# A change to a kernel

A Trainium2 kernel in raw Bass. Each change is traced through the code before it is run; then its result is given, and at the end why.

## The inputs

From the reference program:

~~~python
kernel_name = 'mk_early_fusion_d1_tok_img768_r4_a2e494'
~~~

The reference program's inputs, by name, type and shape:

~~~text
x: float32 [64, 1, 96, 96]
txt: float32 [64, 128, 192]
L0_tok_W: float32 [192, 256]
L0_attn_ln_g: float32 [192]
L0_attn_ln_b: float32 [192]
L0_attn_W_qkv: float32 [192, 576]
L0_attn_b_qkv: float32 [576]
L0_attn_qn_g: float32 [16]
L0_attn_qn_b: float32 [16]
L0_attn_kn_g: float32 [16]
L0_attn_kn_b: float32 [16]
L0_attn_W_proj: float32 [192, 192]
L0_attn_b_proj: float32 [192]
L0_ffn_gumbel_weights: float32 [3]
L0_ffn_n1l_g: float32 [192]
L0_ffn_n1l_b: float32 [192]
L0_ffn_n1s_g: float32 [192]
L0_ffn_n1s_b: float32 [192]
L0_ffn_w_qkv: float32 [192, 576]
L0_ffn_w_proj: float32 [192, 192]
L0_ffn_b_proj: float32 [192]
L0_ffn_n2l_g: float32 [192]
L0_ffn_n2l_b: float32 [192]
L0_ffn_n2s_g: float32 [192]
L0_ffn_n2s_b: float32 [192]
L0_ffn_w_fc1: float32 [192, 768]
L0_ffn_b_fc1: float32 [768]
L0_ffn_w_fc2: float32 [768, 192]
L0_ffn_b_fc2: float32 [192]
~~~

## The kernel

This version passes the check below. Parts that the changes do not touch are left out, as marked.

~~~python
from contextlib import ExitStack
import concourse.bass as bass
from concourse import mybir
F32 = mybir.dt.float32
F16 = mybir.dt.float16
ALU = mybir.AluOpType
ACT = mybir.ActivationFunctionType
AX_X = mybir.AxisListType.X
BATCH = 64
IMG = 36
TXT = 128
SEQ = IMG + TXT
D = 192
H = 12
HD = D // H
PK = 256
HID = 4 * D
EPS = 1e-5
PAIRS = BATCH // 2
LARGE = PAIRS // 2
KEEP = (D, D // 2, D // 3)
P = 128
C = 3
IMG_AT = (0, 64)
IMG_END = 64 + IMG
KT = D // 2
LO = D - P
BLK = 64
NPT = H // 2
HG = 3
NHG = H // HG
TILES = C * NHG
WS = 64.0
SCALE = HD ** -0.5
NHT = HID // P
def heads_of(g):
    h = 2 * HG * (g // 2) + g % 2
    return slice(h, h + 2 * HG - 1, 2)
def at(n, per, k):
    if isinstance(n, int):
        return n * per + k
    j, off = n
    return j * (2 * per) + (off * per + k)
def later(n, k):
    return not isinstance(n, int) or n >= k
def build(nc, a):
    ctx = ExitStack()
    with ctx:
        def sb(name, shape, dt=F32):
            return ctx.enter_context(nc.sbuf_tensor(name, shape, dt))
        def sem(name):
            return ctx.enter_context(nc.semaphore(name))
        def sems(name):
            return [sem(f"{name}{i}") for i in range(2)]
        h1_dram = nc.dram_tensor("h1_scratch", [PAIRS, P, C * D], F32, kind="Internal").ap()
        x2_dram = nc.dram_tensor("x2_scratch", [PAIRS, P, C * D], F32, kind="Internal").ap()
        bank = [ctx.enter_context(nc.psum_tensor(f"bank{i}", [P, 512], F32)) for i in range(8)]
        SM = [bank[0], bank[1]]
        SE = [bank[2], bank[3]]
        TP = [bank[4], bank[5]]
        G0, G1 = bank[6], bank[7]
        QK_BANK = (G0, G1, G0)
        V_BANK = ((G1, 0), (G1, D), (G0, 0))
        O_BANK = (SE[0], SE[1], SE[0])
        Y_BANK = ((SE[1], 0), (SE[1], D), (SE[0], 0))
        def half(b):
            return b[:, :].bitcast(F16)
        def item(b):
            return half(TP[b])[:, 0:NPT * SEQ].rearrange("p (t s) -> p t s", t=NPT)
# ... lines 70 to 74 left out
        w_qkv = {k: sb(f"w_qkv_{k}", [P, 4, 3 * D], F16) for k in ("A", "L", "S")}
        w_prj = {k: sb(f"w_prj_{k}", [P, 4, D], F16) for k in ("A", "L", "S")}
        w_fc1 = {k: sb(f"w_fc1_{k}", [P, 4, HID], F16) for k in ("L", "S")}
        w_fc2 = [sb(f"w_fc2_{i}", [P, NHT, k]) for i, k in enumerate((D,) + KEEP)]
        b_qkv = {k: sb(f"b_qkv_{k}", [P, 3 * D]) for k in ("A", "L", "S")}
        b_prj = {k: sb(f"b_prj_{k}", [P, D]) for k in ("A", "L", "S")}
        b_fc1 = sb("b_fc1", [P, 4, NHT])
        b_fc2 = {k: sb(f"b_fc2_{k}", [P, D]) for k in ("L", "S")}
        gains = sb("gains", [P, 2, D])
# ... lines 84 to 93 left out
        xn = sb("xn", [P, C, D])
        xs = sb("xs", [P, C, 3 * P], F16)
        xt = sb("xt", [P, C, 3, P], F16)
        resx = [sb(f"resx{i}", [P, C, D]) for i in range(2)]
        resb = [sb(f"resb{i}", [P, C, D]) for i in range(2)]
        qk = sb("qk", [P, 2, C, D])
# ... lines 100 to 106 left out
        kT = [sb(f"kT{i}", [P, NPT, 2 * SEQ], F16) for i in range(2)]
        v1 = [sb(f"v1_{i}", [P, C, H, 32]) for i in range(2)]
# ... lines 109 to 112 left out
        on = sb("on", [P, C, D])
        os_ = sb("os_", [P, C, 3 * P], F16)
# ... lines 115 to 132 left out
        s_idm = sem("identity_cleared")
# ... lines 134 to 141 left out
        s_xhi, s_xlo, s_xtpe, s_xt = sem("x_hi"), sem("x_lo"), sem("x_transposed"), sem("xT_ready")
        s_qkmm, s_qk, s_vmm, s_v = sem("qk_multiplied"), sem("qk_copied"), sem("v_multiplied"), sem("v_copied")
# ... lines 144 to 146 left out
        s_qhi, s_khi, s_qlo, s_klo, s_mz = sem("q_hi"), sem("k_hi"), sem("q_lo"), sem("k_lo"), sem("shift_cleared")
        s_ktpe, s_kt, s_qtpe, s_qt = sem("k_transposed"), sem("kT_ready"), sem("q_transposed"), sem("qT_ready")
# ... lines 149 to 152 left out
        s_otpe, s_ot = sem("pv_multiplied"), sem("oT_copied")
        s_onpe, s_rden, s_on = sem("o_transposed"), sem("denominators"), sem("o_normed")
        s_ohi, s_olo, s_oupe, s_ou = sem("o_hi"), sem("o_lo"), sem("ou_transposed"), sem("ou_ready")
# ... lines 156 to 164 left out
        UNITS = 2 * PAIRS
# ... lines 166 to 169 left out
        def run_steps(eng, step):
            n = -2
            while n <= UNITS:
                kinds = [kind(n + i) for i in (-1, 0, 1, 2)]
                end = n
                while [kind(end + i) for i in (-1, 0, 1, 2)] == kinds:
                    end += 1
                pairs = (end - n) // 2
                if n < 2 or n % 2 or pairs < 2:
                    step(n, n % 2, *kinds)
                    n += 1
                else:
                    with eng.Fori(n // 2, n // 2 + pairs) as j:
                        for u in range(2):
                            step((j, u), u, *kinds)
                    n += 2 * pairs
        def plus(n, k):
            return n + k if isinstance(n, int) else (n[0], n[1] + k)
        def pair_of(n, k):
            base = 0 if k == "A" else PAIRS
            return n - base if isinstance(n, int) else n[0] * 2 + (n[1] - base)
# ... lines 191 to 201 left out
        def at_parity(n, per):
            return per * (n // 2 + 1) if isinstance(n, int) else n[0] * per + per * (n[1] // 2 + 1)
        def hin_count(n):
            return 16 * (n // 2 + 1 - PAIRS // 2) if isinstance(n, int) else \
                n[0] * 16 + 16 * (n[1] // 2 + 1 - PAIRS // 2)
        def resx_count(n):
            return at(n, C, C - C * PAIRS)
        def mlp_at(m, k, per, c):
            return at(m, per, c) if k == "L" else at(m, 3 * per, c - 2 * per * LARGE)
        def branch_parity(m, k, br):
            off = m if isinstance(m, int) else m[1]
            return (off if k == "L" else off + br) % 2
# ... lines 214 to 216 left out
            def load(dst, src):
                sp.dma_start(dst, src).then_inc(s_w, 16)
# ... lines 219 to 242 left out
            def index(p):
                return p if isinstance(p, int) else sp.snap(p)
# ... lines 245 to 263 left out
            def step(n, u, ko, kb, kf, kp):
                if kp:
                    load_unit(plus(n, 2), u, kp)
                if ko:
                    store_unit(plus(n, -1), 1 - u, ko)
# ... lines 269 to 294 left out
        def _(pool):
# ... lines 296 to 298 left out
            for m in (idf, idh):
                nc.gpsimd.affine_select(out=m[:, :], in_=m[:, :], compare_op=ALU.not_equal, fill=1.0, base=0,
                                        pattern=[[-1, P]], channel_multiplier=1).then_inc(s_cst, 1)
            nc.gpsimd.memset(ones[:, :], 1.0).then_inc(s_cst, 1)
            nc.gpsimd.memset(neghalf[:, :], -0.5).then_inc(s_cst, 1)
            nc.gpsimd.memset(zeros[:, :], 0.0)
            for t in hin:
# ... lines 306 to 309 left out
            nc.gpsimd.memset(ks[:, :, :], 0.0)
            for t in v1:
                nc.gpsimd.memset(t[:, :, :, :], 0.0)
            nc.gpsimd.memset(ve[:, 0, 0:1], 0.0).then_inc(s_idm, 1)
            pool.wait_ge(s_idm, 3)
            nc.gpsimd.memset(ks[:, :, 2 * HD:2 * HD + 2], 1.0)
            for t in v1:
                last = nc.gpsimd.memset(t[:, :, :, HD:HD + 1], 1.0)
            last.then_inc(s_zero, 1)
            pool.wait_ge(s_zero, 1)
            def power(n):
                pool.wait_ge(s_ve, at(n, 2, 2))
                nc.gpsimd.tensor_tensor(rstd[:, :, :], ve[:, :, :],
                                        neghalf[:, 0:2 * C].rearrange("p (a c) -> p a c", a=2),
                                        ALU.pow).then_inc(s_rstd, 1)
            def residual(n, u, k):
                pool.wait_ge(s_xn, at(n, C, C))
                if k == "A":
                    pool.wait_ge(s_tokin[u], at_parity(n, 32))
                    pool.wait_ge(s_toksb, at(n, 1, 1))
                else:
                    pool.wait_ge(s_resx, resx_count(n))
                if later(n, 2):
                    pool.wait_ge(s_y, at(plus(n, -2), C, C))
                nc.gpsimd.tensor_tensor(resb[u][:, :, :], (hin if k == "A" else resx)[u][:, :, :],
                                        b_prj[k][:, :].unsqueeze(1).to_broadcast([P, C, D]),
                                        ALU.add).then_inc(s_resb, 1)
            def gain(n, k):
                if k != "A":
                    return
                pool.wait_ge(s_sq, at(n, 1, 1))
                nc.gpsimd.tensor_tensor(qk[:, :, :, :], qk[:, :, :, :],
                                        gains[:, :, :].unsqueeze(2).to_broadcast([P, 2, C, D]),
                                        ALU.mult).then_inc(s_qkg, 1)
            def clear_shift(n):
                if later(n, 1):
                    pool.wait_ge(s_qmpe, at(plus(n, -1), 2, 2))
                zero = zeros[:, 0:1].unsqueeze(2).to_broadcast([P, C * H, 2])
                nc.gpsimd.tensor_tensor(qs[:, :, 2 * HD:2 * HD + 2], zero, zero, ALU.add).then_inc(s_mz, 1)
            def step(n, u, ko, kb, kf, kp):
                if kf:
                    gain(plus(n, 1), kf)
                    residual(plus(n, 1), 1 - u, kf)
                    clear_shift(plus(n, 1))
                if kp:
                    power(plus(n, 2))
            pool.wait_ge(s_wv, SETUP_STEPS)
            run_steps(pool, step)
            def mfront(m, u):
                pool.wait_ge(m_ve, at(m, 1, 1))
                nc.gpsimd.tensor_tensor(rstd[:, 0, :], ve[:, 0, :], neghalf[:, 0:C], ALU.pow).then_inc(m_rstd, 1)
            def mres(m, u, k):
                for s in (s_mx2, s_mh1):
                    pool.wait_ge(s[u], at_parity(m, 16))
                if later(m, 2):
                    pool.wait_ge(m_y, at(plus(m, -2), 3, 3))
                nc.gpsimd.tensor_tensor(resb[u][:, :, :], x2in[u][:, :, :], h1in[u][:, :, :],
                                        ALU.add).then_inc(m_r1, 1)
                pool.wait_ge(m_r1, at(m, 1, 1))
                nc.gpsimd.tensor_tensor(resb[u][:, :, :], resb[u][:, :, :],
                                        b_fc2[k][:, :].unsqueeze(1).to_broadcast([P, C, D]),
# ... lines 371 to 378 left out
        def _(act):
            def tok_copy(n, u, k):
                if k != "A":
                    return
                act.wait_ge(s_tokmm, at(n, 1, 1))
                if later(n, 2):
                    act.wait_ge(s_xn, at(plus(n, -2), C, C))
                    act.wait_ge(s_resb, at(plus(n, -2), 1, 1))
                nc.scalar.activation(hin[u][0:IMG_END, 2, :], G1[0:IMG_END, 0:D], ACT.Copy).then_inc(s_toksb, 1)
            def x_high(n):
                act.wait_ge(s_xn, at(n, C, C))
                if later(n, 1):
                    act.wait_ge(s_xtpe, at(plus(n, -1), 2, 2))
                nc.scalar.activation(xs[:, :, 0:D], xn[:, :, :], ACT.Copy).then_inc(s_xhi, 1)
            def rows_copy(n, dst, s_pe, s_done, i):
                c0, cn = ((0, 2), (2, 1))[i]
                if dst is xt and i == 0 and later(n, 1):
                    act.wait_ge(s_vmm, at(plus(n, -1), 2, 2))
                act.wait_ge(s_pe, at(n, 2, i + 1))
                nc.scalar.activation(dst[:, c0:c0 + cn, :, :].rearrange("p c t n -> p (c t n)"),
                                     half(TP[i])[:, 0:3 * cn * P], ACT.Copy).then_inc(s_done, 1)
            def qk_square(n, k):
                if k != "A":
                    return
                act.wait_ge(s_qk, at(n, C, C))
                nc.scalar.activation(sq[:, :, :, :], qk[:, :, :, :], ACT.Square).then_inc(s_sq, 1)
            def head_power(n, k):
                if k != "A":
                    return
                act.wait_ge(s_hve, at(n, 1, 1))
                nc.scalar.activation(hrstd[:, :], hvar[:, :], ACT.Ln).then_inc(s_hln, 1)
                act.wait_ge(s_hln, at(n, 1, 1))
                nc.scalar.activation(hrstd[:, :], hrstd[:, :], ACT.Exp, scale=-0.5).then_inc(s_hrstd, 1)
            def k_high(n, k):
                if k == "A":
                    act.wait_ge(s_qkb, at(n, 1, 1))
                else:
                    act.wait_ge(s_qk, at(n, C, C))
                if later(n, 1):
                    act.wait_ge(s_ktpe, at(plus(n, -1), 2, 2))
                src = qk[:, 1, :, :].rearrange("p c (h d) -> p (c h) d", h=H).unsqueeze(2)
                nc.scalar.activation(ks[:, :, 0:2 * HD].rearrange("p g (r d) -> p g r d", r=2),
                                     src.to_broadcast([P, C * H, 2, HD]), ACT.Copy).then_inc(s_khi, 1)
            def q_high(n):
                if later(n, 1):
                    act.wait_ge(s_qmpe, at(plus(n, -1), 2, 2))
                src = qk[:, 0, :, :].rearrange("p c (h d) -> p (c h) d", h=H).unsqueeze(2)
                dst = qs[:, :, :].rearrange("p g (r d) -> p g r d", d=HD)[:, :, 0:4:3, :]
                nc.scalar.activation(dst, src.to_broadcast([P, C * H, 2, HD]), ACT.Copy,
                                     scale=SCALE).then_inc(s_qhi, 1)
            def heads_copy(n, dst, s_pe, s_done):
                act.wait_ge(s_pe, at(n, 2, 2))
                nc.scalar.activation(dst[:, :, SEQ:2 * SEQ], item(1), ACT.Copy).then_inc(s_done, 1)
            def exps(n, tiles):
                for t in tiles:
                    c, g = divmod(t, NHG)
                    rows = P if c < 2 else IMG_END
                    act.wait_ge(s_st, at(n, TILES, t + 1))
                    if t == 0 and later(n, 1):
                        act.wait_ge(s_otpe, at(plus(n, -1), 2, 2))
                    nc.scalar.activation(probs[0:rows, c, heads_of(g), :],
                                         SE[t % 2][0:rows, 0:HG * SEQ].rearrange("p (h s) -> p h s", h=HG),
                                         ACT.Exp).then_inc(s_ex, 1)
            def o_copy(n):
                for b in range(2):
                    act.wait_ge(s_otpe, at(n, 2, b + 1))
                    if b == 0 and later(n, 1):
                        act.wait_ge(s_onpe, at(plus(n, -1), C, C))
                    o = SM[b][:, 0:3 * SEQ].rearrange("p (g s) -> p g s", g=3)
                    nc.scalar.activation(oT[:, :, b, :], o[:, :, 0:TXT], ACT.Copy).then_inc(s_ot, 1)
                    nc.scalar.activation(oT[:, :, 2, IMG_AT[b]:IMG_AT[b] + IMG], o[:, :, TXT:SEQ],
                                         ACT.Copy).then_inc(s_ot, 1)
            def o_high(n):
                act.wait_ge(s_on, at(n, C, C))
                if later(n, 1):
                    act.wait_ge(s_oupe, at(plus(n, -1), 2, 2))
                nc.scalar.activation(os_[:, :, 0:D], on[:, :, :], ACT.Copy).then_inc(s_ohi, 1)
            def step(n, u, ko, kb, kf, kp):
                prev, nx, n2, v = plus(n, -1), plus(n, 1), plus(n, 2), 1 - u
                if kp:
                    tok_copy(n2, u, kp)
                if kf:
                    qk_square(nx, kf)
                if ko:
                    o_high(prev)
                if kf:
                    head_power(nx, kf)
                if ko:
                    rows_copy(prev, ou, s_oupe, s_ou, 0)
                    rows_copy(prev, ou, s_oupe, s_ou, 1)
                if kb:
                    heads_copy(n, qT[u], s_qmpe, s_qm)
                    exps(n, range(0, 6))
                if kf:
                    k_high(nx, kf)
                if kb:
                    exps(n, range(6, 8))
                if kf:
                    q_high(nx)
                if kb:
                    exps(n, range(8, 10))
                if kf:
                    heads_copy(nx, kT[v], s_ktpe, s_kt)
                if kb:
                    exps(n, range(10, TILES))
                if kp:
                    x_high(n2)
                if kf:
                    heads_copy(nx, qT[v], s_qtpe, s_qt)
                if kb:
                    o_copy(n)
                if kp:
                    rows_copy(n2, xt, s_xtpe, s_xt, 0)
                    rows_copy(n2, xt, s_xtpe, s_xt, 1)
            act.wait_ge(s_wv, SETUP_STEPS)
            run_steps(act, step)
            def mfront(m, u):
                act.wait_ge(m_xn, at(m, C, C))
                if later(m, 1):
                    act.wait_ge(m_tpe, at(plus(m, -1), 2, 2))
                nc.scalar.activation(xs[:, :, 0:D], xn[:, :, :], ACT.Copy).then_inc(m_hi, 1)
            def gelus(m, k, branch, row):
# ... lines 501 to 516 left out
        def _(dve):
            steps = [0]
            def link(ins):
                ins.then_inc(s_wv, 1)
                steps[0] += 1
                dve.wait_ge(s_wv, steps[0])
            V = nc.vector
            dve.wait_ge(s_cst, 4)
            dve.wait_ge(s_w, 16 * SETUP_LOADS)
            def split(dst, raw):
                link(V.tensor_copy(dst[:, 0, :], raw[:, 0, :]))
                link(V.tensor_copy(dst[:, 2, :], raw[:, 1, :]))
                link(V.tensor_tensor(dst[:, 1, :], raw[:, 0, :], dst[:, 0, :], ALU.subtract))
                link(V.memset(dst[LO:P, 3, :], 0.0))
                link(V.tensor_tensor(dst[0:LO, 3, :], raw[0:LO, 1, :], dst[0:LO, 2, :], ALU.subtract))
# ... lines 532 to 539 left out
            for i, (k, raw, norm) in enumerate((("A", raw_qkv[0], 0), ("L", raw_qkv[1], 2), ("S", raw_qkv[1], 4))):
# ... lines 541 to 548 left out
                else:
                    for o, w, bk in ((0, 2 * D, G0), (2 * D, D, G1)):
                        link(V.tensor_copy(b_qkv[k][:, o:o + w], bk[:, 0:w]))
                for t in range(2):
                    link(V.tensor_scalar(scr[:, t, :], raw[:, t, :], bcol[:, norm, t:t + 1], WS,
                                         ALU.mult, ALU.mult))
                    if k == "A":
# ... lines 556 to 573 left out
            link(V.tensor_tensor(b_prj["S"][:, :], b_prj["L"][:, :], coef[:, :], ALU.mult))
            link(V.tensor_tensor(b_fc2["S"][:, :], b_fc2["L"][:, :], coef[:, :], ALU.mult))
# ... lines 576 to 602 left out
            def lows(n, src, dst, s_hi, s_lo):
                dve.wait_ge(s_hi, at(n, 1, 1))
                V.tensor_tensor(dst[:, :, D:2 * P], src[:, :, P:D], dst[:, :, P:D],
                                ALU.subtract).then_inc(s_lo, 1)
                V.tensor_tensor(dst[:, :, 2 * P:3 * P], src[:, :, 0:P], dst[:, :, 0:P],
                                ALU.subtract).then_inc(s_lo, 1)
            def x_stats(n, u, k):
                if k == "A":
                    dve.wait_ge(s_tokin[u], at_parity(n, 32))
                    dve.wait_ge(s_toksb, at(n, 1, 1))
                else:
                    dve.wait_ge(s_hin[u], hin_count(n))
                norm_stats(n, hin[u], s_stats, s_aggr, s_ve, ((1.0 + EPS, EPS * EPS), (1.0, EPS)))
            def x_norm(n, u, k):
                dve.wait_ge(s_rstd, at(n, 1, 1))
                if later(n, 1):
                    dve.wait_ge(s_xhi, at(plus(n, -1), 1, 1))
                for c in range(C):
                    V.tensor_scalar(xn[:, c, :], hin[u][:, c, :], mv[:, c, 0:1], rstd[:, 0, c:c + 1],
                                    ALU.subtract, ALU.mult).then_inc(s_xn, 1)
                if k != "A":
                    dve.wait_ge(s_resb, at(plus(n, -2), 1, 1))
                    for c in range(C):
                        V.tensor_scalar(resx[u][:, c, :], hin[u][:, c, :], mv[:, c, 0:1], rstd[:, 1, c:c + 1],
                                        ALU.subtract, ALU.mult).then_inc(s_resx, 1)
                dve.wait_ge(s_xn, at(n, C, C))
            def qk_copy(n, k, c):
                dve.wait_ge(s_qkmm, at(n, C, c + 1))
                if c == 0 and later(n, 1):
                    dve.wait_ge(s_qhi, at(plus(n, -1), 1, 1))
                V.scalar_tensor_tensor(out=qk[:, :, c, :],
                                       in0=QK_BANK[c][:, 0:2 * D].rearrange("p (a d) -> p a d", a=2),
                                       scalar=1.0 / WS,
                                       in1=b_qkv[k][:, 0:2 * D].rearrange("p (a d) -> p a d", a=2),
                                       op0=ALU.mult, op1=ALU.add).then_inc(s_qk, 1)
            def v_copy(n, u, k, chunks):
                for c in chunks:
                    bk, o = V_BANK[c]
                    dve.wait_ge(s_vmm, at(n, 2, 1 if c < 2 else 2))
                    if c == 0 and later(n, 2):
                        dve.wait_ge(s_otpe, at(plus(n, -2), 2, 2))
                    V.scalar_tensor_tensor(out=v1[u][:, c, :, 0:HD],
                                           in0=bk[:, o:o + D].rearrange("p (h d) -> p h d", h=H), scalar=1.0 / WS,
                                           in1=b_qkv[k][:, 2 * D:3 * D].rearrange("p (h d) -> p h d", h=H),
                                           op0=ALU.mult, op1=ALU.add).then_inc(s_v, 1)
            def head_variance(n, k):
                if k != "A":
                    return
                dve.wait_ge(s_sq, at(n, 1, 1))
                V.tensor_reduce(out=hvar[:, :], in_=sq[:, :, :, :].rearrange("p a c (h d) -> p (a c h) d", h=H),
                                op=ALU.add, axis=AX_X).then_inc(s_hvar, 1)
                dve.wait_ge(s_hvar, at(n, 1, 1))
                V.tensor_scalar(hvar[:, :], hvar[:, :], 1.0 / HD, EPS, ALU.mult, ALU.add).then_inc(s_hve, 1)
            def head_norm(n, k):
                if k != "A":
                    return
                heads = qk[:, :, :, :].rearrange("p a c (h d) -> p (a c h) d", h=H)
                dve.wait_ge(s_hrstd, at(n, 1, 1))
                V.scalar_tensor_tensor(out=newton[:, :], in0=hrstd[:, :], scalar=-0.5, in1=hrstd[:, :],
                                       op0=ALU.mult, op1=ALU.mult).then_inc(s_newton, 1)
                dve.wait_ge(s_newton, at(n, 3, 1))
                V.tensor_tensor(newton[:, :], newton[:, :], hvar[:, :], ALU.mult).then_inc(s_newton, 1)
                dve.wait_ge(s_newton, at(n, 3, 2))
                V.scalar_tensor_tensor(out=hrstd[:, :], in0=newton[:, :], scalar=1.5, in1=hrstd[:, :],
                                       op0=ALU.add, op1=ALU.mult).then_inc(s_newton, 1)
                dve.wait_ge(s_newton, at(n, 3, 3))
                dve.wait_ge(s_qkg, at(n, 1, 1))
                V.tensor_tensor(heads, heads, hrstd[:, :].unsqueeze(2).to_broadcast([P, 72, HD]),
                                ALU.mult).then_inc(s_qkn, 1)
                dve.wait_ge(s_qkn, at(n, 1, 1))
                V.tensor_tensor(qk[:, :, :, :], qk[:, :, :, :],
                                shifts[:, :, :].unsqueeze(2).to_broadcast([P, 2, C, D]),
                                ALU.add).then_inc(s_qkb, 1)
# ... lines 676 to 680 left out
            def q_low(n):
                dve.wait_ge(s_qhi, at(n, 1, 1))
                V.scalar_tensor_tensor(out=qs[:, :, HD:2 * HD],
                                       in0=qk[:, 0, :, :].rearrange("p c (h d) -> p (c h) d", h=H),
                                       scalar=SCALE, in1=qs[:, :, 0:HD], op0=ALU.mult,
                                       op1=ALU.subtract).then_inc(s_qlo, 1)
            def heads_copy(n, dst, s_pe, s_done):
                dve.wait_ge(s_pe, at(n, 2, 1))
                V.tensor_copy(dst[:, :, 0:SEQ], item(0)).then_inc(s_done, 1)
            def maxes(n, tiles):
                for t in tiles:
                    c, g = divmod(t, NHG)
                    rows = P if c < 2 else IMG_END
                    dve.wait_ge(s_sc, at(n, TILES, t + 1))
                    V.tensor_reduce(out=negmax[0:rows, c, heads_of(g)],
                                    in_=SM[t % 2][0:rows, 0:HG * SEQ].rearrange("p (h s) -> p h s", h=HG),
                                    op=ALU.max, axis=AX_X, negate=True).then_inc(s_mx, 1)
            def shift(n):
                dve.wait_ge(s_mx, at(n, TILES, TILES))
                nm = negmax[:, :, :].rearrange("p c h -> p (c h)")
                V.tensor_copy(qs[:, :, 2 * HD], nm).then_inc(s_mh, 1)
                dve.wait_ge(s_mh, at(n, 1, 1))
                V.tensor_tensor(qs[:, :, 2 * HD + 1], nm, qs[:, :, 2 * HD], ALU.subtract).then_inc(s_ml, 1)
            def o_norm(n, c):
                o = O_BANK[c][:, 0:3 * P].rearrange("p (h e) -> p h e", h=H)
                dve.wait_ge(s_onpe, at(n, C, c + 1))
                V.reciprocal(rden[:, c, :], o[:, :, HD]).then_inc(s_rden, 1)
                dve.wait_ge(s_rden, at(n, C, c + 1))
                if c == 0 and later(n, 1):
                    dve.wait_ge(s_ohi, at(plus(n, -1), 1, 1))
                V.tensor_tensor(on[:, c, :].rearrange("p (h d) -> p h d", h=H), o[:, :, 0:HD],
                                rden[:, c, :].unsqueeze(2).to_broadcast([P, H, HD]),
                                ALU.mult).then_inc(s_on, 1)
            def adds(n, u):
                dve.wait_ge(s_resb, at(n, 1, 1))
                if later(n, 2):
                    dve.wait_ge(s_stored[u], at_parity(plus(n, -2), 16))
                for c in range(C):
                    bk, o = Y_BANK[c]
                    dve.wait_ge(s_ype, at(n, 2, 1 if c < 2 else 2))
                    V.scalar_tensor_tensor(out=outb[u][:, c, :], in0=bk[:, o:o + D], scalar=1.0 / WS,
                                           in1=resb[u][:, c, :], op0=ALU.mult, op1=ALU.add).then_inc(s_y, 1)
            def step(n, u, ko, kb, kf, kp):
                prev, nx, n2, v = plus(n, -1), plus(n, 1), plus(n, 2), 1 - u
                if kb:
                    maxes(n, (0, 1))
                if kf:
                    qk_copy(nx, kf, 0)
                    qk_copy(nx, kf, 1)
                if ko:
                    o_norm(prev, 0)
                    o_norm(prev, 1)
                if kb:
                    maxes(n, (2, 3))
                if kf:
                    qk_copy(nx, kf, 2)
                if ko:
                    o_norm(prev, 2)
                if kb:
                    maxes(n, (4, 5))
                if kf:
                    head_variance(nx, kf)
                if ko:
                    dve.wait_ge(s_on, at(prev, C, C))
                    lows(prev, on, os_, s_ohi, s_olo)
                if kb:
                    maxes(n, (6, 7))
                    maxes(n, (8, 9))
                    maxes(n, (10, 11))
                    shift(n)
                if ko:
                    adds(prev, v)
                if kb:
                    heads_copy(n, qT[u], s_qmpe, s_qm)
                if kf:
                    head_norm(nx, kf)
                    v_copy(nx, v, kf, (0, 1))
                    v_copy(nx, v, kf, (2,))
                if kp:
                    x_stats(n2, u, kp)
                if kf:
                    k_low(nx)
                if kp:
                    x_norm(n2, u, kp)
                if kf:
                    q_low(nx)
                    heads_copy(nx, kT[v], s_ktpe, s_kt)
                if kp:
                    lows(n2, xn, xs, s_xhi, s_xlo)
                if kf:
                    heads_copy(nx, qT[v], s_qtpe, s_qt)
            dve.wait_ge(s_zero, 1)
            run_steps(dve, step)
            def mfront(m, u):
                dve.wait_ge(s_mx2[u], at_parity(m, 16))
                norm_stats(m, x2in[u], m_stats, m_aggr, m_ve, ((1.0, EPS),))
                dve.wait_ge(m_rstd, at(m, 1, 1))
                if later(m, 1):
                    dve.wait_ge(m_hi, at(plus(m, -1), 1, 1))
                for c in range(C):
                    V.tensor_scalar(xn[:, c, :], x2in[u][:, c, :], mv[:, c, 0:1], rstd[:, 0, c:c + 1],
                                    ALU.subtract, ALU.mult).then_inc(m_xn, 1)
                dve.wait_ge(m_xn, at(m, C, C))
                lows(m, xn, xs, m_hi, m_lo)
# ... lines 785 to 808 left out
        def _(pe):
# ... lines 810 to 813 left out
            for i, raw in enumerate((raw_qkv[0], raw_qkv[1], raw_qkv[1])):
# ... lines 815 to 818 left out
                last.then_inc(s_bmm, 1)
            pe.wait_ge(s_wv, AFTER_QKV)
            for row, (norm, rows) in enumerate(((7, D), (9, KEEP[0]), (9, KEEP[1]), (9, KEEP[2]))):
                for t in range(NHT):
# ... lines 823 to 826 left out
                    if rows > P:
                        last = mm(o, raw_fc1[0:LO, 1, t * P:(t + 1) * P], bcol[0:LO, norm, 1:2],
                                  start=False, stop=True)
            last.then_inc(s_bmm, 1)
            pe.wait_ge(s_wv, SETUP_STEPS)
            def split_product(out, lhs, w, cols):
                for i, (t, slot) in enumerate(((0, 0), (0, 1), (2, 0), (1, 2), (1, 3))):
                    last = mm(out, lhs[:, t, :], w[:, slot, cols], start=i == 0, stop=i == 4)
                return last
            def transposes_rows(src, s_inc, before):
                for i, chunks in enumerate(((0, 1), (2,))):
                    before(i)
                    for m, c in enumerate(chunks):
                        for t in range(3):
                            last = tr(half(TP[i])[:, (3 * m + t) * P:(3 * m + t + 1) * P],
                                      src[:, c, t * P:(t + 1) * P], idh[:, :])
                    last.then_inc(s_inc, 1)
            def transposes_heads(src, s_inc, before):
                for b in range(2):
                    before(b)
# ... lines 847 to 855 left out
            def tok(n, u, k):
                if k != "A":
                    return
                pe.wait_ge(s_tokin[u], at_parity(n, 32))
                if later(n, 1):
                    pe.wait_ge(s_qk, at(plus(n, -1), C, 2))
                for t in range(2):
                    last = mm(G1[0:IMG_END, 0:D], patches[u][:, t, :], tokw[:, t, :], start=t == 0, stop=t == 1)
                last.then_inc(s_tokmm, 1)
            def x_transposes(n):
                pe.wait_ge(s_xlo, at(n, 2, 2))
                def before(i):
                    if later(n, 1):
                        pe.wait_ge(s_qt, at(plus(n, -1), 2, 2))
                transposes_rows(xs, s_xtpe, before)
            def qk_product(n, k, c):
                if c == 0:
                    pe.wait_ge(s_xt, at(n, 2, 2))
                    if later(n, 1):
                        pe.wait_ge(s_v, at(plus(n, -1), C, C))
                elif c == 2:
                    pe.wait_ge(s_qk, at(n, C, 1))
                split_product(QK_BANK[c][:, 0:2 * D], xt[:, c, :, :], w_qkv[k],
                              slice(0, 2 * D)).then_inc(s_qkmm, 1)
            def v_product(n, k, chunks, kp):
                pe.wait_ge(s_qk, at(n, C, 2 if chunks[0] == 0 else 3))
                if kp == "A" and chunks[0] == 0:
                    pe.wait_ge(s_toksb, at(plus(n, 1), 1, 1))
                for c in chunks:
                    bk, o = V_BANK[c]
                    last = split_product(bk[:, o:o + D], xt[:, c, :, :], w_qkv[k], slice(2 * D, 3 * D))
                last.then_inc(s_vmm, 1)
            def k_transposes(n):
                pe.wait_ge(s_klo, at(n, 1, 1))
                def before(b):
                    if later(n, 1):
                        pe.wait_ge(s_qm, at(plus(n, -1), 2, 2))
                    else:
                        pe.wait_ge(s_xt, at(n, 2, 2))
                transposes_heads(ks, s_ktpe, before)
            def q_transposes(n):
                pe.wait_ge(s_qlo, at(n, 1, 1))
                pe.wait_ge(s_mz, at(n, 1, 1))
                def before(b):
                    pe.wait_ge(s_kt, at(n, 2, 2))
# ... lines 901 to 920 left out
            def max_scores(n, u, tiles):
                if tiles[0] == 0:
                    pe.wait_ge(s_kt, at(n, 2, 2))
                    pe.wait_ge(s_qt, at(n, 2, 2))
                    if later(n, 1):
                        pe.wait_ge(s_ot, at(plus(n, -1), 4, 4))
                scores(n, u, tiles, SM, False, s_mx, s_sc)
            def exp_scores(n, u, tiles):
                if tiles[0] == 0:
                    if later(n, 1):
                        pe.wait_ge(s_y, at(plus(n, -1), C, C))
                    pe.wait_ge(s_qm, at(n, 2, 2))
                scores(n, u, tiles, SE, True, s_ex, s_st)
            def shift(n, ko, kf):
                pe.wait_ge(s_ml, at(n, 1, 1))
                def before(b):
                    if ko:
                        pe.wait_ge(s_ou, at(plus(n, -1), 2, 2))
                    else:
                        pe.wait_ge(s_xt, at(plus(n, 1), 2, 2))
                transposes_heads(qs, s_qmpe, before)
            def pv_text(n, u, b, groups):
                for g in groups:
                    for h in range(4 * g, 4 * g + 4):
                        q = 32 * (h % 4)
                        mm(SM[b][q:q + 32, g * SEQ:(g + 1) * SEQ], v1[u][:, b, h, :], probs[:, b, h, :],
                           start=g == 0, stop=False, tile_position=(0, q), skip_group_check=True)
            def pv_first(n, u, b):
                pe.wait_ge(s_ex, at(n, TILES, NHG * (b + 1)))
                if b == 0:
                    pe.wait_ge(s_v, at(n, C, C))
                pv_text(n, u, b, (0, 1, 2) if b == 0 else (0, 1))
            def pv_rest(n, u):
                pe.wait_ge(s_ex, at(n, TILES, TILES))
                pv_text(n, u, 1, (2,))
                for b in range(2):
                    r = IMG_AT[b]
                    for h in range(H):
                        g, q = h // 4, 32 * (h % 4)
                        last = mm(SM[b][q:q + 32, g * SEQ:(g + 1) * SEQ], v1[u][r:r + IMG, 2, h, :],
                                  probs[r:r + IMG, 2, h, :], start=False, stop=g == 2, tile_position=(r, q),
                                  skip_group_check=True)
                    last.then_inc(s_otpe, 1)
            def o_transposes(n, c):
                if c == 0:
                    pe.wait_ge(s_ot, at(n, 4, 4))
                elif c == 2:
                    pe.wait_ge(s_on, at(n, C, 1))
                for g in range(3):
                    last = tr(O_BANK[c][:, g * P:(g + 1) * P], oT[:, g, c, :], idf[:, :])
                last.then_inc(s_onpe, 1)
            def ou_transposes(n, kf):
                pe.wait_ge(s_olo, at(n, 2, 2))
                def before(i):
                    if kf:
                        pe.wait_ge(s_xt, at(plus(n, 2), 2, 2))
                transposes_rows(os_, s_oupe, before)
            def proj(n, k):
                pe.wait_ge(s_ou, at(n, 2, 2))
                pe.wait_ge(s_on, at(n, C, C))
                for c in range(C):
                    bk, o = Y_BANK[c]
                    last = split_product(bk[:, o:o + D], ou[:, c, :, :], w_prj[k], slice(0, D))
                    if c:
                        last.then_inc(s_ype, 1)
            def step(n, u, ko, kb, kf, kp):
                prev, nx, n2 = plus(n, -1), plus(n, 1), plus(n, 2)
                if kb:
                    max_scores(n, u, (0, 1))
                if kf:
                    qk_product(nx, kf, 0)
                    qk_product(nx, kf, 1)
                if ko:
                    o_transposes(prev, 0)
                    o_transposes(prev, 1)
                if kb:
                    max_scores(n, u, (2, 3))
                if kf:
                    qk_product(nx, kf, 2)
                if ko:
                    o_transposes(prev, 2)
                if kb:
                    max_scores(n, u, (4, 5))
                if kp:
                    tok(n2, u, kp)
                if kb:
                    max_scores(n, u, (6, 7))
                    max_scores(n, u, (8, 9))
                if ko:
                    ou_transposes(prev, kf)
                if kb:
                    max_scores(n, u, (10, 11))
                if ko:
                    proj(prev, ko)
                if kb:
                    shift(n, ko, kf)
                if kf:
                    v_product(nx, kf, (0, 1), kp)
                    v_product(nx, kf, (2,), kp)
                if kb:
                    exp_scores(n, u, range(0, 6))
                    pv_first(n, u, 0)
                    exp_scores(n, u, range(6, 8))
                if kf:
                    k_transposes(nx)
                if kb:
                    exp_scores(n, u, range(8, 10))
                    pv_first(n, u, 1)
                    exp_scores(n, u, range(10, TILES))
                if kf:
                    q_transposes(nx)
                if kb:
                    pv_rest(n, u)
                if kp:
                    x_transposes(n2)
# ... lines 1036 to 1089 left out
NORMS = ("attn_ln_g", "attn_ln_b", "ffn_n1l_g", "ffn_n1l_b", "ffn_n1s_g", "ffn_n1s_b",
         "ffn_n2l_g", "ffn_n2l_b", "ffn_n2s_g", "ffn_n2s_b")
SETUP_LOADS = 1 + 5 * 3 + 1 + 3 * len(NORMS) + 6 + 4
AFTER_QKV = 20 + 11 + 4
SETUP_STEPS = 92
def kernel(x, txt, L0_tok_W, L0_attn_ln_g, L0_attn_ln_b, L0_attn_W_qkv, L0_attn_b_qkv, L0_attn_qn_g,
           L0_attn_qn_b, L0_attn_kn_g, L0_attn_kn_b, L0_attn_W_proj, L0_attn_b_proj, L0_ffn_gumbel_weights,
           L0_ffn_n1l_g, L0_ffn_n1l_b, L0_ffn_n1s_g, L0_ffn_n1s_b, L0_ffn_w_qkv, L0_ffn_w_proj,
# ... lines 1098 to 1118 left out
    a = {k: nc.dram_tensor(f"in_{k}", v.shape, mybir.dt.from_np(v.dtype), kind="ExternalInput").ap()
         for k, v in arrays.items()}
    a["out"] = nc.dram_tensor("out_0", (BATCH, SEQ, D), F32, kind="ExternalOutput").ap()
# ... lines 1122 to 1125 left out
~~~

## The check

Each version is built for the chip and then run in the instruction-level simulator with its race detector on. The run must end, and the outputs must be finite and agree with the reference within bounds. A version can fail by a data race, a semaphore race, a deadlock, NaN or inf, wrong values, a read of memory that it has not written, or a refusal by the build. The simulator fills memory that was never written with NaN and refuses most reads of bytes that still belong to an earlier tile.

## Change 1, to the kernel above

~~~diff
--- before.py
+++ after.py
@@ -32,6 +32,7 @@
 TILES = C * NHG
 WS = 64.0
 SCALE = HD ** -0.5
+LOW_ROW = 32
 NHT = HID // P
 def heads_of(g):
     h = 2 * HG * (g // 2) + g % 2
@@ -77,6 +78,8 @@
         w_fc1 = {k: sb(f"w_fc1_{k}", [P, 4, HID], F16) for k in ("L", "S")}
         w_fc2 = [sb(f"w_fc2_{i}", [P, NHT, k]) for i, k in enumerate((D,) + KEEP)]
         b_qkv = {k: sb(f"b_qkv_{k}", [P, 3 * D]) for k in ("A", "L", "S")}
+        b_row = {k: sb(f"b_row_{k}", [LOW_ROW + 1, 3 * D], F16) for k in ("A", "L", "S")}
+        both_rows = sb("both_rows", [LOW_ROW + 1, P], F16)
         b_prj = {k: sb(f"b_prj_{k}", [P, D]) for k in ("A", "L", "S")}
         b_fc1 = sb("b_fc1", [P, 4, NHT])
         b_fc2 = {k: sb(f"b_fc2_{k}", [P, D]) for k in ("L", "S")}
@@ -310,9 +313,12 @@
             nc.gpsimd.memset(ks[:, :, :], 0.0)
             for t in v1:
                 nc.gpsimd.memset(t[:, :, :, :], 0.0)
+            nc.gpsimd.memset(both_rows[:, :], 0.0)
             nc.gpsimd.memset(ve[:, 0, 0:1], 0.0).then_inc(s_idm, 1)
             pool.wait_ge(s_idm, 3)
             nc.gpsimd.memset(ks[:, :, 2 * HD:2 * HD + 2], 1.0)
+            for r in (0, LOW_ROW):
+                nc.gpsimd.memset(both_rows[r:r + 1, :], 1.0)
             for t in v1:
                 last = nc.gpsimd.memset(t[:, :, :, HD:HD + 1], 1.0)
             last.then_inc(s_zero, 1)
@@ -341,6 +347,12 @@
                 nc.gpsimd.tensor_tensor(qk[:, :, :, :], qk[:, :, :, :],
                                         gains[:, :, :].unsqueeze(2).to_broadcast([P, 2, C, D]),
                                         ALU.mult).then_inc(s_qkg, 1)
+            def lows(n, src, dst, s_hi, s_lo):
+                pool.wait_ge(s_hi, at(n, 1, 1))
+                nc.gpsimd.tensor_tensor(dst[:, :, D:2 * P], src[:, :, P:D], dst[:, :, P:D],
+                                        ALU.subtract).then_inc(s_lo, 1)
+                nc.gpsimd.tensor_tensor(dst[:, :, 2 * P:3 * P], src[:, :, 0:P], dst[:, :, 0:P],
+                                        ALU.subtract).then_inc(s_lo, 1)
             def clear_shift(n):
                 if later(n, 1):
                     pool.wait_ge(s_qmpe, at(plus(n, -1), 2, 2))
@@ -349,10 +361,14 @@
             def step(n, u, ko, kb, kf, kp):
                 if kf:
                     gain(plus(n, 1), kf)
+                if ko:
+                    lows(plus(n, -1), on, os_, s_ohi, s_olo)
+                if kf:
                     residual(plus(n, 1), 1 - u, kf)
                     clear_shift(plus(n, 1))
                 if kp:
                     power(plus(n, 2))
+                    lows(plus(n, 2), xn, xs, s_xhi, s_xlo)
             pool.wait_ge(s_wv, SETUP_STEPS)
             run_steps(pool, step)
             def mfront(m, u):
@@ -397,6 +413,22 @@
                 act.wait_ge(s_pe, at(n, 2, i + 1))
                 nc.scalar.activation(dst[:, c0:c0 + cn, :, :].rearrange("p c t n -> p (c t n)"),
                                      half(TP[i])[:, 0:3 * cn * P], ACT.Copy).then_inc(s_done, 1)
+            def qk_copy(n, c):
+                act.wait_ge(s_qkmm, at(n, C, c + 1))
+                if c == 0 and later(n, 1):
+                    act.wait_ge(s_qlo, at(plus(n, -1), 1, 1))
+                nc.scalar.activation(qk[:, :, c, :],
+                                     QK_BANK[c][:, 0:2 * D].rearrange("p (a d) -> p a d", a=2),
+                                     ACT.Copy, scale=1.0 / WS).then_inc(s_qk, 1)
+            def v_copy(n, u, chunks):
+                c0, cn = chunks[0], len(chunks)
+                bk, o = V_BANK[c0]
+                act.wait_ge(s_vmm, at(n, 2, 1 if c0 < 2 else 2))
+                if c0 == 0 and later(n, 2):
+                    act.wait_ge(s_otpe, at(plus(n, -2), 2, 2))
+                nc.scalar.activation(v1[u][:, c0:c0 + cn, :, 0:HD],
+                                     bk[:, o:o + cn * D].rearrange("p (c h d) -> p c h d", c=cn, h=H),
+                                     ACT.Copy, scale=1.0 / WS).then_inc(s_v, 1)
             def qk_square(n, k):
                 if k != "A":
                     return
@@ -455,10 +487,13 @@
                 nc.scalar.activation(os_[:, :, 0:D], on[:, :, :], ACT.Copy).then_inc(s_ohi, 1)
             def step(n, u, ko, kb, kf, kp):
                 prev, nx, n2, v = plus(n, -1), plus(n, 1), plus(n, 2), 1 - u
+                if kf:
+                    qk_copy(nx, 0)
+                    qk_copy(nx, 1)
+                    qk_copy(nx, 2)
+                    qk_square(nx, kf)
                 if kp:
                     tok_copy(n2, u, kp)
-                if kf:
-                    qk_square(nx, kf)
                 if ko:
                     o_high(prev)
                 if kf:
@@ -466,23 +501,27 @@
                 if ko:
                     rows_copy(prev, ou, s_oupe, s_ou, 0)
                     rows_copy(prev, ou, s_oupe, s_ou, 1)
+                if kf:
+                    v_copy(nx, v, (0, 1))
+                    v_copy(nx, v, (2,))
                 if kb:
                     heads_copy(n, qT[u], s_qmpe, s_qm)
+                if kf:
+                    k_high(nx, kf)
+                if kb:
                     exps(n, range(0, 6))
                 if kf:
-                    k_high(nx, kf)
+                    q_high(nx)
                 if kb:
                     exps(n, range(6, 8))
                 if kf:
-                    q_high(nx)
+                    heads_copy(nx, kT[v], s_ktpe, s_kt)
                 if kb:
                     exps(n, range(8, 10))
-                if kf:
-                    heads_copy(nx, kT[v], s_ktpe, s_kt)
-                if kb:
-                    exps(n, range(10, TILES))
                 if kp:
                     x_high(n2)
+                if kb:
+                    exps(n, range(10, TILES))
                 if kf:
                     heads_copy(nx, qT[v], s_qtpe, s_qt)
                 if kb:
@@ -549,6 +588,11 @@
                 else:
                     for o, w, bk in ((0, 2 * D, G0), (2 * D, D, G1)):
                         link(V.tensor_copy(b_qkv[k][:, o:o + w], bk[:, 0:w]))
+                scaled = b_qkv[k][0:LOW_ROW + 1, :]
+                link(V.tensor_scalar(scaled, scaled, WS, None, ALU.mult))
+                link(V.tensor_copy(b_row[k][:, :], scaled))
+                link(V.tensor_tensor(b_row[k][LOW_ROW:LOW_ROW + 1, :], scaled[LOW_ROW:LOW_ROW + 1, :],
+                                     b_row[k][LOW_ROW:LOW_ROW + 1, :], ALU.subtract))
                 for t in range(2):
                     link(V.tensor_scalar(scr[:, t, :], raw[:, t, :], bcol[:, norm, t:t + 1], WS,
                                          ALU.mult, ALU.mult))
@@ -626,25 +670,6 @@
                         V.tensor_scalar(resx[u][:, c, :], hin[u][:, c, :], mv[:, c, 0:1], rstd[:, 1, c:c + 1],
                                         ALU.subtract, ALU.mult).then_inc(s_resx, 1)
                 dve.wait_ge(s_xn, at(n, C, C))
-            def qk_copy(n, k, c):
-                dve.wait_ge(s_qkmm, at(n, C, c + 1))
-                if c == 0 and later(n, 1):
-                    dve.wait_ge(s_qhi, at(plus(n, -1), 1, 1))
-                V.scalar_tensor_tensor(out=qk[:, :, c, :],
-                                       in0=QK_BANK[c][:, 0:2 * D].rearrange("p (a d) -> p a d", a=2),
-                                       scalar=1.0 / WS,
-                                       in1=b_qkv[k][:, 0:2 * D].rearrange("p (a d) -> p a d", a=2),
-                                       op0=ALU.mult, op1=ALU.add).then_inc(s_qk, 1)
-            def v_copy(n, u, k, chunks):
-                for c in chunks:
-                    bk, o = V_BANK[c]
-                    dve.wait_ge(s_vmm, at(n, 2, 1 if c < 2 else 2))
-                    if c == 0 and later(n, 2):
-                        dve.wait_ge(s_otpe, at(plus(n, -2), 2, 2))
-                    V.scalar_tensor_tensor(out=v1[u][:, c, :, 0:HD],
-                                           in0=bk[:, o:o + D].rearrange("p (h d) -> p h d", h=H), scalar=1.0 / WS,
-                                           in1=b_qkv[k][:, 2 * D:3 * D].rearrange("p (h d) -> p h d", h=H),
-                                           op0=ALU.mult, op1=ALU.add).then_inc(s_v, 1)
             def head_variance(n, k):
                 if k != "A":
                     return
@@ -724,38 +749,29 @@
                 prev, nx, n2, v = plus(n, -1), plus(n, 1), plus(n, 2), 1 - u
                 if kb:
                     maxes(n, (0, 1))
-                if kf:
-                    qk_copy(nx, kf, 0)
-                    qk_copy(nx, kf, 1)
                 if ko:
                     o_norm(prev, 0)
                     o_norm(prev, 1)
                 if kb:
                     maxes(n, (2, 3))
-                if kf:
-                    qk_copy(nx, kf, 2)
                 if ko:
                     o_norm(prev, 2)
                 if kb:
                     maxes(n, (4, 5))
                 if kf:
                     head_variance(nx, kf)
-                if ko:
-                    dve.wait_ge(s_on, at(prev, C, C))
-                    lows(prev, on, os_, s_ohi, s_olo)
                 if kb:
                     maxes(n, (6, 7))
                     maxes(n, (8, 9))
+                if kf:
+                    head_norm(nx, kf)
+                if kb:
                     maxes(n, (10, 11))
                     shift(n)
                 if ko:
                     adds(prev, v)
                 if kb:
                     heads_copy(n, qT[u], s_qmpe, s_qm)
-                if kf:
-                    head_norm(nx, kf)
-                    v_copy(nx, v, kf, (0, 1))
-                    v_copy(nx, v, kf, (2,))
                 if kp:
                     x_stats(n2, u, kp)
                 if kf:
@@ -765,8 +781,6 @@
                 if kf:
                     q_low(nx)
                     heads_copy(nx, kT[v], s_ktpe, s_kt)
-                if kp:
-                    lows(n2, xn, xs, s_xhi, s_xlo)
                 if kf:
                     heads_copy(nx, qT[v], s_qtpe, s_qt)
             dve.wait_ge(s_zero, 1)
@@ -829,9 +843,11 @@
                                   start=False, stop=True)
             last.then_inc(s_bmm, 1)
             pe.wait_ge(s_wv, SETUP_STEPS)
-            def split_product(out, lhs, w, cols):
+            def split_product(out, lhs, w, cols, bias=None):
+                if bias is not None:
+                    mm(out, both_rows[:, :], bias[:, cols], start=True, stop=False)
                 for i, (t, slot) in enumerate(((0, 0), (0, 1), (2, 0), (1, 2), (1, 3))):
-                    last = mm(out, lhs[:, t, :], w[:, slot, cols], start=i == 0, stop=i == 4)
+                    last = mm(out, lhs[:, t, :], w[:, slot, cols], start=i == 0 and bias is None, stop=i == 4)
                 return last
             def transposes_rows(src, s_inc, before):
                 for i, chunks in enumerate(((0, 1), (2,))):
@@ -872,18 +888,19 @@
                 if c == 0:
                     pe.wait_ge(s_xt, at(n, 2, 2))
                     if later(n, 1):
-                        pe.wait_ge(s_v, at(plus(n, -1), C, C))
+                        pe.wait_ge(s_v, at(plus(n, -1), 2, 2))
                 elif c == 2:
                     pe.wait_ge(s_qk, at(n, C, 1))
                 split_product(QK_BANK[c][:, 0:2 * D], xt[:, c, :, :], w_qkv[k],
-                              slice(0, 2 * D)).then_inc(s_qkmm, 1)
+                              slice(0, 2 * D), b_row[k]).then_inc(s_qkmm, 1)
             def v_product(n, k, chunks, kp):
                 pe.wait_ge(s_qk, at(n, C, 2 if chunks[0] == 0 else 3))
                 if kp == "A" and chunks[0] == 0:
                     pe.wait_ge(s_toksb, at(plus(n, 1), 1, 1))
                 for c in chunks:
                     bk, o = V_BANK[c]
-                    last = split_product(bk[:, o:o + D], xt[:, c, :, :], w_qkv[k], slice(2 * D, 3 * D))
+                    last = split_product(bk[:, o:o + D], xt[:, c, :, :], w_qkv[k], slice(2 * D, 3 * D),
+                                         b_row[k])
                 last.then_inc(s_vmm, 1)
             def k_transposes(n):
                 pe.wait_ge(s_klo, at(n, 1, 1))
@@ -948,7 +965,7 @@
             def pv_first(n, u, b):
                 pe.wait_ge(s_ex, at(n, TILES, NHG * (b + 1)))
                 if b == 0:
-                    pe.wait_ge(s_v, at(n, C, C))
+                    pe.wait_ge(s_v, at(n, 2, 2))
                 pv_text(n, u, b, (0, 1, 2) if b == 0 else (0, 1))
             def pv_rest(n, u):
                 pe.wait_ge(s_ex, at(n, TILES, TILES))
@@ -993,10 +1010,10 @@
                 if ko:
                     o_transposes(prev, 0)
                     o_transposes(prev, 1)
+                if kf:
+                    qk_product(nx, kf, 2)
                 if kb:
                     max_scores(n, u, (2, 3))
-                if kf:
-                    qk_product(nx, kf, 2)
                 if ko:
                     o_transposes(prev, 2)
                 if kb:
@@ -1005,17 +1022,19 @@
                     tok(n2, u, kp)
                 if kb:
                     max_scores(n, u, (6, 7))
+                if ko:
+                    ou_transposes(prev, kf)
+                if kb:
                     max_scores(n, u, (8, 9))
                 if ko:
-                    ou_transposes(prev, kf)
+                    proj(prev, ko)
                 if kb:
                     max_scores(n, u, (10, 11))
-                if ko:
-                    proj(prev, ko)
+                if kf:
+                    v_product(nx, kf, (0, 1), kp)
                 if kb:
                     shift(n, ko, kf)
                 if kf:
-                    v_product(nx, kf, (0, 1), kp)
                     v_product(nx, kf, (2,), kp)
                 if kb:
                     exp_scores(n, u, range(0, 6))
@@ -1090,8 +1109,8 @@
 NORMS = ("attn_ln_g", "attn_ln_b", "ffn_n1l_g", "ffn_n1l_b", "ffn_n1s_g", "ffn_n1s_b",
          "ffn_n2l_g", "ffn_n2l_b", "ffn_n2s_g", "ffn_n2s_b")
 SETUP_LOADS = 1 + 5 * 3 + 1 + 3 * len(NORMS) + 6 + 4
-AFTER_QKV = 20 + 11 + 4
-SETUP_STEPS = 92
+AFTER_QKV = 23 + 14 + 4
+SETUP_STEPS = 101
 def kernel(x, txt, L0_tok_W, L0_attn_ln_g, L0_attn_ln_b, L0_attn_W_qkv, L0_attn_b_qkv, L0_attn_qn_g,
            L0_attn_qn_b, L0_attn_kn_g, L0_attn_kn_b, L0_attn_W_proj, L0_attn_b_proj, L0_ffn_gumbel_weights,
            L0_ffn_n1l_g, L0_ffn_n1l_b, L0_ffn_n1s_g, L0_ffn_n1s_b, L0_ffn_w_qkv, L0_ffn_w_proj,
~~~

### Trace

1. The diff, hunk by hunk.
- `LOW_ROW = 32`; new SBUF tensors `b_row[k]` [33, 576] F16 and `both_rows` [33, 128] F16.
- Pool setup: `both_rows` set to 0, then rows 0 and 32 set to 1.
- Pool: new `lows` (`on`, `os_`, `xn`, `xs`; `s_ohi`, `s_olo`, `s_xhi`, `s_xlo`), called for n-1 and n+2.
- ACT: new `qk_copy` (G0/G1 to `qk`, `s_qk`) and `v_copy` (G1/G0 to `v1`, two `s_v` increments per unit).
- ACT step reordered: `v_copy` now stands before `heads_copy(n, qT[u], s_qmpe, s_qm)`; `k_high`, `q_high`, `x_high` move earlier.
- DVE setup: three more `link` steps per k, writing `b_qkv[k][0:33]` and `b_row[k]`.
- DVE: `qk_copy`, `v_copy` and the attention calls of `lows` removed; `head_norm` moves earlier.
- PE: `split_product` gains a bias matmul; `s_v` waits go from 3 to 2 per unit; step reordered, with `v_product(nx,(0,1))`, `shift`, `v_product(nx,(2,))` in that order.
- `AFTER_QKV` 35 to 41, `SETUP_STEPS` 92 to 101.

2. Counts. Three links times three k is 9, and 92 + 9 = 101. `AFTER_QKV` grows by 6, not 9. The terms 20 and 11 each gain 3 and the term 4 gains none. A wait for 41 is lower than 44, so it is reachable. Whether it covers enough depends on left-out lines 541 to 548 and 556 to 573. `s_v`: `v_copy` runs twice per unit and both PE waits use `at(.., 2, 2)`; the counts agree.

3. New operands and first writers. `both_rows` is zeroed before `pool.wait_ge(s_idm, 3)` and its ones are written before `last.then_inc(s_zero, 1)`. PE reads it first in `qk_product(0, 0)`, after `s_xt`, which comes through `s_xhi` and `s_xn` from DVE's `x_norm`, behind `dve.wait_ge(s_zero, 1)`. `b_row` is fully written by `tensor_copy(b_row[k][:, :], scaled)` before `s_wv` reaches 101, which PE waits for. The subtract has both inputs at partition 32, the same quadrant. The bias matmul contracts over 33 partitions: row 0 is the high part, row 32 the low part, the rest meet zeros. After `scale=1.0 / WS` this returns the bias. In G1 chunk 0 finishes its six matmuls before chunk 1's `start=True`, which clears bits and keeps data, as the Trainium skill's page "PSUM — Partial Sum Buffer" states. Pool `lows` touches SBUF only, which is legal for GpSimd.

4. Removed waits. `dve.wait_ge(s_on, at(prev, C, C))` goes with the DVE `lows(prev, ...)`; Pool's `lows` waits `s_ohi`, and `o_high` waits that same `s_on` value, so `on` is complete. The overwrite side is open. `x_norm(n2)` rewrites `xn` after `s_xhi` of n2-1 only, and Pool's `lows(n2-1)` reads `xn`. It also waits `s_rstd` at n2, from `power(n2)`, which follows `lows(n2-1)` on Pool; in addition DVE's earlier `heads_copy(n, s_qmpe)` sits behind PE's `x_transposes(n2-1)`, which waited `s_xlo`. That chain closes it. `o_norm(prev, 0)` rewrites `on`, read by Pool's `lows(prev-1)`: it waits `s_onpe` from PE, behind `ou_transposes(prev-1)` and its `s_olo` wait. Closed as well.

5. First trips. `kind` is left out; the step takes kinds of n-1, n, n+1, n+2, so step -2 has only kp, step -1 has kf and kp.
Step -1, PE: `qk_product(0,0..2)`, `tok(1)`, both `v_product(0)`, `k_transposes(0)`, `q_transposes(0)`, `x_transposes(1)`. ACT: `qk_copy` brings `s_qk` to 3; `tok(1)` needs 2; `tok_copy(1)` brings `s_toksb` to 2, as `v_product` needs; `s_vmm` reaches 2 and `v_copy` brings `s_v` to 2. `head_norm(0)` on DVE feeds `k_high(0)`, then `k_low`, `s_klo`. `x_high(1)` needs `s_xn` 6 from `x_norm(1)`, which needs `power(1)`, which follows `residual(0)` and `clear_shift(0)` on Pool with no pending wait. Pool's `lows(1)` then gets `s_xhi` 2. Every wait of this step can be met.

6. Step 0 (ko false, kb, kf, kp). PE order: `max_scores(0,(0,1))`, `qk_product(1,0..2)`, further `max_scores`, `tok(2)`, `max_scores(0,(10,11))`, `v_product(1,(0,1))`, `shift(0)`, `v_product(1,(2,))`, `exp_scores(0, range(0,6))`.
Does ACT's `v_copy(1,(2,))` ahead of `heads_copy(0, qT, s_qmpe, s_qm)` form a cycle? `v_copy(1,(0,1))` waits `s_vmm` 3, given by the first `v_product`. `v_copy(1,(2,))` waits 4. `shift(0)` waits `s_ml` 1 (DVE `shift`, after the maxes; `head_norm(1)` before it needs `head_power(1)` and `gain(1)`, both earlier on ACT and Pool) and `s_xt` 4, already reached. `v_product(1,(2,))` waits `s_qk` 6, reached. So `s_vmm` reaches 4 without `s_qm`, ACT goes on, and `exp_scores` gets `s_qm` 2. No cycle here.
Later: ACT `k_high(1)`, exps 0 to 5, `q_high(1)`, exps 6, 7, then `heads_copy(1, kT)` waits `s_ktpe` 4. PE issues `k_transposes(1)` after `exp_scores(6,8)`; it needs `s_klo` 2 from `k_low(1)`, reached on DVE after `x_stats(2)`. `x_high(2)` before exps 10, 11 needs `x_norm(2)`, which needs `power(2)`: Pool's `residual(1)` needs `s_xn` 6, `clear_shift(1)` needs `s_qmpe` 2. All are reached without exps 10, 11.

7. Step 1 and the middle (all four kinds). Pool: `gain(2)`, `lows(0)` waits `s_ohi` 1. ACT: `qk_copy(2,0..2)`, `qk_square`, `tok_copy(3)`, then `o_high(0)`. `tok_copy(3)` waits `s_tokmm` 4, `s_xn` 6, `s_resb` 2; `residual(1)` ran in step 0. PE's `tok(3)` stands before `ou_transposes(0)`, so it is not held by `s_olo`. `maxes(6..9)` on DVE follow `head_variance(2)`, needing only `s_sq`. `head_norm(2)` needs `head_power(2)`, after `o_high(0)`. DVE's `maxes(10,11)` need PE past `proj(0)`, which needs `s_ou` from `rows_copy`, after `head_power`. The chain is acyclic.

8. Banks and `qk`. G1: `qk_copy(nx,1)` read, then `tok` write (`s_qk` ..2), `tok_copy`, then `v_product` (`s_toksb`). G0: `v_product(2)` waits `s_qk` ..3; the next `qk_product` waits `s_v`. TP: `shift` waits `s_ou`. SE: `proj` follows the `s_on` wait. `qk_copy(nx,0)` overwrites `qk` after `s_qlo` of n; `k_low` precedes `q_low` on DVE. ACT's own earlier reads `k_high(n)` and `q_high(n)` are covered since `q_low` waits `s_qhi`. Pool's `gain(n)` is covered through `s_qkg`, waited by DVE before `q_low`. `q_high(nx)` has no wait on `qk`, but follows `k_high`'s wait on ACT. `x_high(n2)` overwrites `xs` after `s_xtpe`, behind `s_xlo`. `v_copy` writes `v1[v]` after `s_otpe` of nx-2; on its first trips Pool's memsets are ordered through `s_vmm` back to `s_zero`.

9. Units 32 to 63 (k not "A"). `x_norm(n2)` waits `s_resb` of n2-2 = n, from the previous step. `residual(nx)` waits `s_y` of n-1... `adds(prev)` on DVE follows `proj(prev)`, which needs `s_olo` from Pool's `lows(prev)`, placed before `residual`. That order avoids a cycle. With kp false at the end, `v_product(0,1)` still waits `s_qk`. In the last step only ko runs, `o_high`, `lows`, `ou_transposes` and `proj` among its calls.

10. Weighing. No cycle, no count mismatch and no unordered access shows in the printed lines. `scores`, `transposes_heads`, `k_low`, `kind` and parts of setup are left out, as is the space total; growth is about 3.7 KiB per partition. The riskiest new access is Pool's read of `xn` in `lows`, against `x_norm`'s rewrite, closed through `pe.wait_ge(s_xlo, at(n, 2, 2))` and the later `s_qmpe` wait. The forecast is a pass.

Verdict before the run: it passes the check (chance of passing: 66 in 100).

### Result

The version failed with a data race.

~~~text
RaceCondition: Serialization hazard (Pool instruction with Q7 core 2 writing SBUF partitions 32-47 then Pool instruction with Q7 core 0 writing SBUF partitions 32-47): the earlier instruction is Pool instruction #23 and engine Pool is only synchronized with Pool instructions through #22 when the current instruction issues; two Q7 cores both reading, or both writing, the same 16 SBUF partitions at the same time can corrupt data and hang the Pool engine (seen on trn2 hardware). Make the Pool engine wait for the earlier instruction's completion before it issues the current one.
Earlier instruction:
I-516 :  PL Memset wait:S[identity_cleared]>=3 out=[dt.float16@ks_set+32:[[2304, 128], [64, 36], [1, 2]]] mode=Const constant=15360 
Current instruction:
I-518 :  PL Memset out=[dt.float16@both_rows_set+4096:[[128, 1], [1, 128]]] mode=Const constant=15360 
~~~

## Trying a fix

The message pairs two setup instructions on Pool. I-516, #23, sets columns 32 and 33 of `ks` to 1.0 on 128 partitions, so Q7 core 2 writes partitions 32-47. I-518 is the `r = LOW_ROW` pass of the added loop. It starts at partition 32, where cores count from the operand's start, so core 0 writes partition 32. `pool.wait_ge(s_idm, 3)` covers only work through #22, so both cores may write one group of 16 at once. The added row memset after the `ks` one set this off. The following `v1` memsets repeat the slip in reverse: core 2 returns to partitions 32-47 behind core 0. This repair puts waits on both sides. Moving the rows directly behind the existing wait supplies the first; one increment and wait supply the second.

~~~diff
--- before.py
+++ after.py
@@ -317,7 +317,9 @@
             nc.gpsimd.memset(ve[:, 0, 0:1], 0.0).then_inc(s_idm, 1)
             pool.wait_ge(s_idm, 3)
+            for r in (0, LOW_ROW):
+                last = nc.gpsimd.memset(both_rows[r:r + 1, :], 1.0)
+            last.then_inc(s_idm, 1)
+            pool.wait_ge(s_idm, 4)
             nc.gpsimd.memset(ks[:, :, 2 * HD:2 * HD + 2], 1.0)
-            for r in (0, LOW_ROW):
-                nc.gpsimd.memset(both_rows[r:r + 1, :], 1.0)
             for t in v1:
                 last = nc.gpsimd.memset(t[:, :, :, HD:HD + 1], 1.0)
~~~

The wait for 3 orders the zeroing before the partition-32 memset, and the wait for 4 orders that memset before the full-height `ks` and `v1` memsets. The row 0 and row 32 memsets both run on core 0. The fourth increment follows the three already counted, so a wait for fewer stays safe, and no space is added. The remaining risk is a fault hidden behind setup: the reordered steps, the left-out scores, or the setup counts `AFTER_QKV` and `SETUP_STEPS`. Chance of passing: 77 in 100.

The patched version passed the check.

The pass confirms that the reported pair is ordered and that no second fault stood behind it in the check; the patched version was not run on a chip. The patch cures the fault and keeps the whole change. It gives up only the overlap of the `ks` and `v1` memsets with the two row memsets, once in setup. No run tested the wait for 4 alone, so its need rests on the rule and the code. The printed lines show no other place to mend.

## Why change 1 failed

The rule comes from the message: two Q7 cores must not both write, or both read, the same 16 SBUF partitions at once; the reported pair shows that this holds even in different tensors. The Trainium skill's page "GPSIMD Engine Reference" says that consecutive Pool instructions are no barrier between cores.

In the kernel before the change, the `ks` memset is followed by `v1` memsets that also start at partition 0, so each partition keeps its core and no wait is needed between them.

The message says that this can corrupt data and hang the Pool engine, as seen on trn2; neither version was run on a chip.

The trace in hindsight. Step 3 stopped short: one check is missing. It says `both_rows` "is zeroed before `pool.wait_ge(s_idm, 3)` and its ones are written before `last.then_inc(s_zero, 1)`", and then follows only the reader on PE. It did not ask whether Pool instructions on different tensors need an order among themselves, and never compared the new memsets with their neighbours on Pool.

The printed code showed the difference: `both_rows[r:r + 1, :]` with `r = LOW_ROW` starts at partition 32, while the memsets of `ks` before it and `v1` after it start at partition 0 and cover partition 32, with no wait in between. The skill's warning about Q7 cores was reason to ask which core serves that row.

Step 10's "no unordered access shows in the printed lines" is therefore false. Its growth figure is slightly off: 3 × 1152 + 256 = 3712 bytes, about 3.6 KiB.

To carry over. When a change adds a GpSimd compute instruction with an operand that starts at another partition than its neighbours' operands (here 32 against 0), find the core that serves each group of 16 partitions. Where two different cores would both write, or both read, the same group, check that a completion wait orders the two instructions, before and after the new one, even when the tensors differ.
